# A change to a kernel

A Trainium2 kernel in Tile for eight cores. Each change is traced through the code before it is run; then its result is given, and at the end why.

## The inputs

From the reference program:

~~~python
kernel_name = 'mk_xattn_seq_d2_seqx_r4_f9a3ee'
~~~

The reference program's inputs, by name, type and shape, before any split over the cores:

~~~text
x: bfloat16 [128, 128, 256]
ctx_1024: bfloat16 [128, 128, 256]
mask_1x1xSxS2_fk1: bfloat16 [1, 1, 128, 128]
mask_Bx1x1xS2_fk0: bfloat16 [128, 1, 1, 128]
L0_xattn_mask: bfloat16 [256, 256]
L0_xattn_wq: bfloat16 [128, 16, 3]
L0_xattn_wk: bfloat16 [128, 16, 3]
L0_xattn_wv: bfloat16 [128, 16, 3]
L0_xattn_gamma: bfloat16 [128]
L0_xattn_beta: bfloat16 [128]
L1_xattn_mha1_wq: bfloat16 [256, 256]
L1_xattn_mha1_bq: bfloat16 [256]
L1_xattn_mha1_wk: bfloat16 [256, 256]
L1_xattn_mha1_bk: bfloat16 [256]
L1_xattn_mha1_wv: bfloat16 [256, 256]
L1_xattn_mha1_bv: bfloat16 [256]
L1_xattn_mha1_wo: bfloat16 [256, 256]
L1_xattn_mha1_bo: bfloat16 [256]
L1_xattn_mha2_wq: bfloat16 [256, 256]
L1_xattn_mha2_bq: bfloat16 [256]
L1_xattn_mha2_wk: bfloat16 [256, 256]
L1_xattn_mha2_bk: bfloat16 [256]
L1_xattn_mha2_wv: bfloat16 [256, 256]
L1_xattn_mha2_bv: bfloat16 [256]
L1_xattn_mha2_wo: bfloat16 [256, 256]
L1_xattn_mha2_bo: bfloat16 [256]
L1_xattn_ffn_w1: bfloat16 [256, 1024]
L1_xattn_ffn_b1: bfloat16 [1024]
L1_xattn_ffn_w2: bfloat16 [1024, 256]
L1_xattn_ffn_b2: bfloat16 [256]
L1_xattn_ln1_g: bfloat16 [256]
L1_xattn_ln1_b: bfloat16 [256]
L1_xattn_ln2_g: bfloat16 [256]
L1_xattn_ln2_b: bfloat16 [256]
L1_xattn_ln3_g: bfloat16 [256]
L1_xattn_ln3_b: bfloat16 [256]
~~~

## The kernel

This version passes the check below.

~~~python
from concourse import bass, mybir
from concourse.masks import make_identity
F32 = mybir.dt.float32
BF = mybir.dt.bfloat16
ACT = mybir.ActivationFunctionType
ALU = mybir.AluOpType
AX = mybir.AxisListType
NU = 8
LAG = 4
SHIFT2 = 30.0
SUM_LO, SUM_HI = 1e-30, 1e30
def input_shard_spec():
    ax = ("core_a", "core_b", "hbm")
    return {
        "x": (ax, None, None),
        "ctx_1024": (ax, None, None),
        "mask_Bx1x1xS2_fk0": (ax, None, None, None),
    }
class NS:
    pass
def bc(ap, n):
    return ap.unsqueeze(1).to_broadcast([128, n, ap.shape[1]])
def load_unit(tc, P, W, u, ins):
    nc = tc.nc
    ts = []
    for n, src in (("xp", "x"), ("cp", "ctx_1024")):
        t = P.io.tile([128, 2, 258], BF, name=n, bufs=2 if W.safe else {"xp": 4, "cp": 7}[n])
        nc.sync.dma_start(out=t[:, :, 1:257], in_=ins[src][bass.ds(2 * u, 2), :, :].rearrange("b c l -> c b l"))
        nc.gpsimd.tensor_copy(t[:, :, 0:258:257], t[:, :, 2:256:253])
        ts.append(t)
    return ts
def setup_a(tc, ins, P):
    nc = tc.nc
    W = NS()
    W.safe = False
    c = P.const
    m8 = c.tile([128, 8], F32, name="m8")
    nc.gpsimd.memset(m8[:], 1.0)
    nc.gpsimd.affine_select(out=m8[:], in_=m8[:], pattern=[[-16, 8]], compare_op=ALU.is_ge, fill=0.0, base=0, channel_multiplier=1)
    nc.gpsimd.affine_select(out=m8[:], in_=m8[:], pattern=[[16, 8]], compare_op=ALU.is_ge, fill=0.0, base=15, channel_multiplier=-1)
    W.ident = c.tile([128, 128], BF, name="ident")
    make_identity(nc, W.ident[:])
    wc = {}
    for n in ("wq", "wk", "wv"):
        wc[n] = c.tile([128, 16, 3], BF, name="w_c" + n)
        nc.scalar.dma_start(out=wc[n][:], in_=ins["L0_xattn_" + n][:, :, :])
    W.io0 = load_unit(tc, P, W, 0, ins)
    m0 = c.tile([128, 2, 256], BF, name="w_m0")
    nc.sync.dma_start(out=m0[:], in_=ins["L0_xattn_mask"][:, :].rearrange("(t p) k -> p t k", p=128))
    meo = c.tile([128, 2], F32, name="meo")
    W.me, W.mo = meo[:, 0:1], meo[:, 1:2]
    for n in ("wq", "wk", "wv"):
        wt = c.tile([128, 3, 128], BF, name="ct" + n)
        ps = P.ps.tile([128, 3, 128], BF, name="ps_w", tag="a")
        for t in range(3):
            ex = P.tmp.tile([128, 8, 16], BF, name="ex")
            nc.vector.tensor_tensor(out=ex[:], in0=bc(wc[n][:, :, t], 8), in1=m8[:].unsqueeze(2).to_broadcast([128, 8, 16]), op=ALU.mult)
            nc.tensor.transpose(ps[:, t, :], ex[:].rearrange("p g i -> p (g i)"), W.ident[:])
        nc.vector.tensor_copy(wt[:], ps[:])
        setattr(W, "c" + n, wt)
        if n == "wq":
            nc.vector.tensor_reduce(out=meo[:], in_=m8[:].rearrange("p (g e) -> p e g", e=2), axis=AX.X, op=ALU.add)
    e0 = c.tile([128, 2, 256], BF, name="e0")
    nc.scalar.activation(e0[:], m0[:], ACT.Exp, scale=-1e9)
    W.e0 = e0
    W.eps = {}
    for e in (1e-5, 1e-6):
        W.eps[e] = c.tile([128, 1], F32, name="eps%d" % len(W.eps))
        nc.vector.memset(W.eps[e][:], e)
    W.onec = c.tile([128, 1], BF, name="onec")
    nc.vector.memset(W.onec[:], 1.0)
    W.va0 = [c.tile([128, 4, 8, 17], BF, name="va0_%d" % i) for i in range(3)]
    W.va1 = [c.tile([128, 2, 16, 17], BF, name="va1_%d" % i) for i in range(3)]
    W.va2 = [c.tile([128, 2, 16, 17], BF, name="va2_%d" % i) for i in range(3)]
    for v in W.va0 + W.va1 + W.va2:
        nc.vector.memset(v[:, :, :, 16:17], 1.0)
    return W
def setup_b(tc, ins, P, W):
    nc = tc.nc
    c = P.const
    def load(name, shape, ap, eng):
        t = c.tile(shape, BF, name="w_" + name)
        eng.dma_start(out=t[:], in_=ap)
        return t
    W.g0 = load("g0", [128, 128], ins["L0_xattn_gamma"][:].unsqueeze(0).to_broadcast([128, 128]), nc.sync)
    W.b0 = load("b0", [128, 128], ins["L0_xattn_beta"][:].unsqueeze(0).to_broadcast([128, 128]), nc.sync)
    for n in ("wk", "wq", "wv", "wo"):
        setattr(W, "mha1" + n, load("mha1" + n, [128, 2, 256], ins["L1_xattn_mha1_" + n][:, :].rearrange("(t p) f -> p t f", p=128), nc.sync))
    rows = c.tile([28, 128], BF, name="vrows")
    names = ["mha1_bq", "mha1_bk", "mha1_bv", "mha2_bq", "mha2_bk", "mha2_bv", "ln1_g", "ln1_b", "ln2_g", "ln2_b"]
    r = 0
    W.col = {}
    for i, n in enumerate(names):
        nc.sync.dma_start(out=rows[r:r + 2, :], in_=ins["L1_xattn_" + n][:].rearrange("(t p) -> t p", p=128))
        W.col[n] = r
        r += 2
    nc.sync.dma_start(out=rows[r:r + 8, :], in_=ins["L1_xattn_ffn_b1"][:].rearrange("(t p) -> t p", p=128))
    W.col["ffn_b1"] = r
    mb = load("mb", [128, 128], ins["mask_1x1xSxS2_fk1"][0, 0, 0:1, :].to_broadcast([128, 128]), nc.sync)
    brow = c.tile([1, 3, 256], BF, name="brow")
    for i, n in enumerate(("mha1_bo", "mha2_bo", "ffn_b2")):
        nc.sync.dma_start(out=brow[:, i, :], in_=ins["L1_xattn_" + n][:].unsqueeze(0))
    m2 = load("m2", [16, 128], ins["mask_Bx1x1xS2_fk0"][:, 0, 0, :], nc.sync)
    for n in ("wk", "wq", "wv", "wo"):
        setattr(W, "mha2" + n, load("mha2" + n, [128, 2, 256], ins["L1_xattn_mha2_" + n][:, :].rearrange("(t p) f -> p t f", p=128), nc.sync))
    W.w1 = load("w1", [128, 2, 1024], ins["L1_xattn_ffn_w1"][:, :].rearrange("(t p) f -> p t f", p=128), nc.sync)
    W.w2 = load("w2", [128, 8, 256], ins["L1_xattn_ffn_w2"][:, :].rearrange("(t p) f -> p t f", p=128), nc.sync)
    W.g3 = load("g3", [128, 256], ins["L1_xattn_ln3_g"][:].unsqueeze(0).to_broadcast([128, 256]), nc.sync)
    W.b3 = load("b3", [128, 256], ins["L1_xattn_ln3_b"][:].unsqueeze(0).to_broadcast([128, 256]), nc.sync)
    ps = P.ps.tile([128, 28], BF, name="ps_v", tag="a")
    nc.tensor.transpose(ps[:], rows[:], W.ident[0:28, 0:28])
    W.cols = c.tile([128, 28], F32, name="cols")
    nc.vector.tensor_copy(W.cols[:], ps[:])
    colsb = c.tile([128, 28], BF, name="colsb")
    nc.vector.tensor_copy(colsb[:], W.cols[:])
    W.ones2 = c.tile([128, 128], BF, name="ones2")
    nc.vector.memset(W.ones2[:], 0.0)
    nc.vector.memset(W.ones2[0:1, :], 1.0)
    W.brows = c.tile([128, 3, 256], BF, name="brows")
    nc.vector.memset(W.brows[:], 0.0)
    for i, k in enumerate(("mha1", "mha2")):
        ps = P.ps.tile([1, 256], F32, name="ps_b", tag="a")
        cv = W.col[k + "_bv"]
        for t in range(2):
            nc.tensor.matmul(ps[:], colsb[:, cv + t:cv + t + 1], getattr(W, k + "wo")[:, t, :], start=(t == 0), stop=(t == 1))
        nc.vector.tensor_tensor(out=W.brows[0:1, i, :], in0=ps[:], in1=brow[:, i, :], op=ALU.add)
    nc.vector.tensor_copy(W.brows[0:1, 2, :], brow[:, 2, :])
    W.rg, W.rb = {}, {}
    for i, n in ((1, "ln1"), (2, "ln2")):
        W.rg[n] = load("rg" + n, [128, 256], ins["L1_xattn_%s_g" % n][:].unsqueeze(0).to_broadcast([128, 256]), nc.sync)
        t = load("rb" + n, [128, 256], ins["L1_xattn_%s_b" % n][:].unsqueeze(0).to_broadcast([128, 256]), nc.sync)
        ps = P.ps.tile([128, 256], F32, name="ps_r", tag="a")
        nc.tensor.matmul(ps[:], W.ones2[:], W.brows[:, i, :], start=True, stop=True)
        W.rb[n] = c.tile([128, 256], BF, name="rbb" + n)
        nc.vector.tensor_tensor(out=W.rb[n][:], in0=ps[:], in1=t[:], op=ALU.add)
    ps = P.ps.tile([128, 16], BF, name="ps_m2", tag="a")
    nc.tensor.transpose(ps[:], m2[:], W.ident[0:16, 0:16])
    W.m2c = c.tile([128, 16], F32, name="m2c")
    nc.vector.tensor_scalar(W.m2c[:], ps[:], -1e9, -SHIFT2, op0=ALU.mult, op1=ALU.add)
    W.mb = mb
    pieces = (-3992977408.0, -7012352.0, -10240.0)
    assert sum(pieces) == -4e9
    pid3 = c.tile([128, 4], F32, name="pid3")
    nc.gpsimd.iota(pid3[:], pattern=[[-32, 4]], base=0, channel_multiplier=1, allow_small_or_imprecise_dtypes=True)
    sel = c.tile([128, 3, 4], F32, name="sel")
    for i in range(3):
        nc.vector.tensor_scalar(sel[:, i, :], pid3[:], float(i), pieces[i], op0=ALU.is_equal, op1=ALU.mult)
    val = c.tile([128, 1], F32, name="val")
    nc.vector.tensor_reduce(out=val[:], in_=sel[:], axis=AX.XY, op=ALU.add)
    W.crow = c.tile([128, 512], BF, name="crow")
    nc.vector.memset(W.crow[:], 1.0)
    nc.vector.tensor_scalar(W.crow[:], W.crow[:], val[:], None, op0=ALU.mult)
    mm = c.tile([128, 1], F32, name="mm")
    nc.vector.tensor_reduce(out=mm[:], in_=mb[:], axis=AX.X, op=ALU.min)
    W.mmb = c.tile([128, 1], F32, name="mmb")
    nc.vector.tensor_scalar(W.mmb[:], mm[:], 1e9, None, op0=ALU.mult)
def rstd_of(nc, P, W, mv, n, eps):
    ln = P.st.tile([128, 4], F32, name="ln")
    nc.scalar.activation(ln[:, 0:n], mv[:, 0:n, 1], ACT.Ln, bias=W.eps[eps][:])
    rs = P.st.tile([128, 4], F32, name="rs")
    nc.scalar.activation(rs[:, 0:n], ln[:, 0:n], ACT.Exp, scale=-0.5)
    return rs
def masked_pair(nc, P, W, qf, shape, tag):
    qe = P.w.tile(shape, BF, name="qe" + tag)
    qo = P.w.tile(shape, BF, name="qo" + tag)
    nc.vector.tensor_scalar(qe[:], qf[:], W.me, None, op0=ALU.mult)
    nc.gpsimd.tensor_scalar(qo[:], qf[:], W.mo, 1.0, op0=ALU.mult, op1=ALU.mult)
    return qe, qo
def rc_of(P, W, u, o):
    if W.safe:
        return P.st.tile([128, 16], F32, name="src")[:]
    return P.rc[:, 96 * u + o:96 * u + o + 16]
def causal(nc, p, n):
    nc.gpsimd.affine_select(out=p, in_=p, pattern=[[0, n], [1, 128]], compare_op=ALU.is_ge, fill=0.0, base=0, channel_multiplier=-1)
def layer0(tc, P, W, u, ins):
    nc = tc.nc
    xp, cp = W.io0 if u is P.u0 else load_unit(tc, P, W, u, ins)
    psq = P.ps.tile([128, 2, 256], F32, name="psq", tag="a")
    for t in range(3):
        nc.tensor.matmul(psq[:], W.cwq[:, t, :], xp[:, :, t:t + 256], start=(t == 0), stop=(t == 2))
    qf = P.w.tile([128, 2, 256], BF, name="qf0")
    nc.scalar.copy(qf[:], psq[:])
    qe, qo = masked_pair(nc, P, W, qf, [128, 2, 256], "0")
    yield
    psk = P.ps.tile([128, 2, 256], F32, name="psk", tag="a")
    for t in range(3):
        nc.tensor.matmul(psk[:], W.cwk[:, t, :], cp[:, :, t:t + 256], start=(t == 0), stop=(t == 2))
    kf = P.w.tile([128, 2, 256], BF, name="kf0")
    nc.vector.tensor_copy(kf[:], psk[:])
    yield
    psv = P.ps.tile([128, 4, 128], F32, name="psv", tag="a")
    for b in range(2):
        for kt in range(2):
            for t in range(3):
                nc.tensor.matmul(psv[:, b * 2 + kt, :], cp[:, b, kt * 128 + t:kt * 128 + t + 128], W.cwv[:, t, :], start=(t == 0), stop=(t == 2))
    va = W.va0[0 if W.safe else u % 3]
    nc.scalar.copy(va[:, :, :, 0:16], psv[:].rearrange("p k (h d) -> p k h d", d=16))
    yield
    pt0, pt1 = {}, {}
    sc = float(8.0 ** -0.5)
    def scores0(b):
        ss = [P.ps2.tile([128, 2, 512], F32, name="s2", tag="s") for _ in range(2)]
        for e, q in ((0, qe), (1, qo)):
            for g in range(4):
                r = 32 * g
                nc.tensor.matmul(ss[g // 2][:, g % 2, e * 256:(e + 1) * 256], kf[r:r + 32, b, 0:128], q[r:r + 32, b, :], start=True, stop=True)
        for half in range(2):
            p = P.pt.tile([128, 4, 256], BF, name="pt0")
            nc.scalar.activation(p[:].rearrange("p (g e) q -> p g (e q)", g=2), ss[half][:], ACT.Exp, scale=sc)
            causal(nc, p[:, :, 0:128], 4)
            pt0[b, half] = p
    def scores1():
        ss = [P.ps2.tile([128, 2, 512], F32, name="s2", tag="s") for _ in range(2)]
        for b in range(2):
            for e, q in ((0, qe), (1, qo)):
                for g in range(4):
                    r = 32 * g
                    o = (b * 2 + e) * 128
                    nc.tensor.matmul(ss[g // 2][:, g % 2, o:o + 128], kf[r:r + 32, b, 128:256], q[r:r + 32, b, 128:256], start=True, stop=True)
        for half in range(2):
            p = P.pt.tile([128, 8, 128], BF, name="pt1")
            nc.scalar.activation(p[:].rearrange("p (g e) q -> p g (e q)", g=2), ss[half][:], ACT.Exp, scale=sc)
            causal(nc, p[:], 8)
            pt1[half] = p
    if not W.safe:
        scores1()
        yield
        yield
        scores0(0)
        yield
        yield
        scores0(1)
        yield
        yield
    xr = P.w.tile([128, 4, 128], F32, name="xr")
    mv = P.st.tile([128, 4, 2], F32, name="mv")
    bs = P.st.tile([128, 4, 6], F32, name="bs")
    for b in range(2):
        po = P.ps.tile([128, 16, 17], F32, name="po", tag="a")
        for qt in range(2):
            for h in range(8):
                if W.safe:
                    r, q = 32 * (h // 2), (qe, qo)[h % 2]
                    pT = safe_head(nc, P, W, q[r:r + 32, b, qt * 128:(qt + 1) * 128], kf[r:r + 32, b, :], W.M0[:, qt, :], sc)
                    for kt in range(2):
                        nc.tensor.matmul(po[:, qt * 8 + h, :], pT[:, kt, :], va[:, b * 2 + kt, h, :], start=(kt == 0), stop=(kt == 1))
                    continue
                half, ge = h // 4, h % 4
                o, m = qt * 8 + h, min(3, 8 - h)
                nc.tensor.matmul(po[:, o:o + m, :], pt0[b, half][:, ge, qt * 128:(qt + 1) * 128], va[:, b * 2, h:h + m, :], start=True, stop=(qt == 0))
                if qt == 1:
                    nc.tensor.matmul(po[:, o:o + m, :], pt1[half][:, (ge // 2) * 4 + b * 2 + ge % 2, :], va[:, b * 2 + 1, h:h + m, :], start=False, stop=True)
        psx = P.ps.tile([128, 2, 128], BF, name="psx", tag="a")
        for qt in range(2):
            nc.tensor.transpose(psx[:, qt, :], xp[:, b, 1 + qt * 128:129 + qt * 128], W.ident[:])
        rc = rc_of(P, W, u, 16 * b)
        nc.vector.reciprocal(rc, po[:, :, 16])
        on = P.w.tile([128, 16, 16], F32, name="on0")
        nc.vector.tensor_tensor(out=on[:], in0=po[:, :, 0:16], in1=rc.unsqueeze(2).to_broadcast([128, 16, 16]), op=ALU.mult)
        nc.vector.tensor_tensor(out=xr[:, 2 * b:2 * b + 2, :], in0=psx[:], in1=on[:].rearrange("p (t h) d -> p t (h d)", t=2), op=ALU.add)
        yield
        for qt in range(2):
            nc.vector.bn_stats(out=bs[:, 2 * b + qt, :], in_=xr[:, 2 * b + qt, :])
        for qt in range(2):
            nc.vector.bn_aggr(out=mv[:, 2 * b + qt, :], in_=bs[:, 2 * b + qt, :])
    yield
    rs = rstd_of(nc, P, W, mv, 4, 1e-5)
    yield
    z = P.w.tile([128, 4, 128], BF, name="z0")
    for i in range(4):
        nc.vector.tensor_scalar(z[:, i, :], xr[:, i, :], mv[:, i, 0:1], rs[:, i:i + 1], op0=ALU.subtract, op1=ALU.mult)
    x1 = P.l.tile([128, 4, 128], BF, name="x1")
    nc.vector.tensor_tensor(out=x1[:], in0=z[:], in1=bc(W.g0[:], 4), op=ALU.mult)
    nc.vector.tensor_tensor(out=x1[:], in0=x1[:], in1=bc(W.b0[:], 4), op=ALU.add)
    return x1, cp
def context(tc, P, W, cp):
    nc = tc.nc
    psc = P.ps.tile([128, 4, 128], BF, name="psc", tag="a")
    for b in range(2):
        for t in range(2):
            nc.tensor.transpose(psc[:, b * 2 + t, :], cp[:, b, 1 + t * 128:129 + t * 128], W.ident[:])
    cT = P.l.tile([128, 4, 128], BF, name="cT", bufs=2)
    nc.vector.tensor_copy(cT[:], psc[:])
    return cT
def mha(tc, P, W, u, k, xq, xkv, res=None):
    nc = tc.nc
    first = k == "mha1"
    wq, wk, wv, wo = (getattr(W, k + n) for n in ("wq", "wk", "wv", "wo"))
    xq4 = xq[:].rearrange("p (b t) c -> p b t c", b=2)
    xk4 = xkv[:].rearrange("p (b t) c -> p b t c", b=2)
    def proj(w, x4, bias, name):
        ps = P.ps.tile([128, 2, 2, 128], F32, name="psp", tag="a")
        for t in range(2):
            for dt in range(2):
                nc.tensor.matmul(ps[:, t, :, :], w[:, dt, t * 128:(t + 1) * 128], x4[:, :, dt, :], start=(dt == 0), stop=(dt == 1))
        o = P.w.tile([128, 2, 2, 128], BF, name=name)
        cb = W.col[k + bias]
        nc.vector.tensor_tensor(out=o[:].rearrange("p t b c -> p t (b c)"), in0=ps[:].rearrange("p t b c -> p t (b c)"),
                                in1=W.cols[:, cb:cb + 2].unsqueeze(2).to_broadcast([128, 2, 256]), op=ALU.add)
        return o
    qf = proj(wq, xq4, "_bq", "qf" + k)
    yield
    kf = proj(wk, xk4, "_bk", "kf" + k)
    qe, qo = masked_pair(nc, P, W, qf, [128, 2, 2, 128], k)
    yield
    psv = P.ps.tile([128, 2, 256], F32, name="psv1", tag="a")
    for b in range(2):
        for dt in range(2):
            nc.tensor.matmul(psv[:, b, :], xk4[:, b, dt, :], wv[:, dt, :], start=(dt == 0), stop=(dt == 1))
    if first:
        va = W.va1[0 if W.safe else u % 3]
        nc.scalar.copy(va[:, :, :, 0:16], psv[:].rearrange("p b (h d) -> p b h d", d=16))
    else:
        va = W.va2[0 if W.safe else u % 3]
        nc.scalar.copy(va[:, :, :, 0:16], psv[:].rearrange("p b (h d) -> p b h d", d=16))
    yield
    ats = []
    for b in range(2):
        pts = []
        if not W.safe:
            ss = [P.ps2.tile([128, 2, 512], F32, name="s2", tag="s") for _ in range(2)]
            if first:
                for g in range(4):
                    r = 32 * g
                    nc.tensor.matmul(ss[g // 2][:, g % 2, :], W.mb[r:r + 32, :], W.crow[r:r + 32, :], start=True, stop=False)
            for t in range(2):
                for e, q in ((0, qe), (1, qo)):
                    for g in range(4):
                        r = 32 * g
                        o = (t * 2 + e) * 128
                        nc.tensor.matmul(ss[g // 2][:, g % 2, o:o + 128], kf[r:r + 32, t, b, :], q[r:r + 32, t, b, :], start=not first, stop=(not first or (t == 1 and e == 1)))
            bias = W.mmb[:] if first else W.m2c[:, 2 * u + b:2 * u + b + 1]
            for half in range(2):
                p = P.pt.tile([128, 2, 4, 128], BF, name="ptm")
                nc.scalar.activation(p[:].rearrange("p g e q -> p g (e q)"), ss[half][:], ACT.Exp, scale=0.25, bias=bias)
                pts.append(p)
            yield
            yield
        po = P.ps.tile([128, 16, 17], F32, name="po1", tag="a")
        for h in range(16):
            t, g, e = h // 8, (h % 8) // 2, h % 2
            if W.safe:
                r, q = 32 * g, (qe, qo)[e]
                pT = safe_head(nc, P, W, q[r:r + 32, t, b, :], kf[r:r + 32, t, b, :], (W.M1 if first else W.M2[b])[:], 0.25)
                nc.tensor.matmul(po[:, h, :], pT[:, 0, :], va[:, b, h, :], start=True, stop=True)
                continue
            m = min(3, 16 - h)
            nc.tensor.matmul(po[:, h:h + m, :], pts[g // 2][:, g % 2, t * 2 + e, :], va[:, b, h:h + m, :], start=True, stop=True)
        rc = rc_of(P, W, u, (32 if first else 64) + 16 * b)
        nc.vector.reciprocal(rc, po[:, :, 16])
        at = P.w.tile([128, 16, 16], BF, name="at" + k)
        nc.vector.tensor_tensor(out=at[:], in0=po[:, :, 0:16], in1=rc.unsqueeze(2).to_broadcast([128, 16, 16]), op=ALU.mult)
        ats.append(at)
    yield
    psT = P.ps.tile([128, 4, 128], BF, name="psT", tag="a")
    for b in range(2):
        for t in range(2):
            nc.tensor.transpose(psT[:, b * 2 + t, :], ats[b][:, 8 * t:8 * t + 8, :].rearrange("p h d -> p (h d)"), W.ident[:])
    aT = P.w.tile([128, 4, 128], BF, name="aT" + k)
    nc.vector.tensor_copy(aT[:], psT[:])
    yield
    psy = P.ps.tile([128, 2, 256], F32, name="psy", tag="a")
    for b in range(2):
        if first:
            nc.tensor.matmul(psy[:, b, :], W.ones2[:], W.brows[:, 0, :], start=True, stop=False)
            for t in range(2):
                nc.tensor.matmul(psy[:, b, t * 128:(t + 1) * 128], xq[:, b * 2 + t, :], W.ident[:], start=False, stop=False)
        for t in range(2):
            nc.tensor.matmul(psy[:, b, :], aT[:, b * 2 + t, :], wo[:, t, :], start=(not first and t == 0), stop=(t == 1))
    z = yield from norm(tc, P, W, psy, "1" if first else "2", res)
    yield
    name = "ln1" if first else "ln2"
    psz = P.ps.tile([128, 2, 2, 128], BF, name="psz", tag="a")
    for b in range(2):
        for t in range(2):
            nc.tensor.transpose(psz[:, b, t, :], z[:, b, t * 128:(t + 1) * 128], W.ident[:])
    o = P.l.tile([128, 4, 128], BF, name="o" + name)
    o4 = o[:].rearrange("p (b t) c -> p b t c", b=2)
    cg, cb = W.col[name + "_g"], W.col[name + "_b"]
    for t in range(2):
        nc.vector.tensor_scalar(o4[:, :, t, :], psz[:, :, t, :], W.cols[:, cg + t:cg + t + 1], W.cols[:, cb + t:cb + t + 1], op0=ALU.mult, op1=ALU.add)
    rn = P.l.tile([128, 2, 256], BF, name="r" + name, bufs=3)
    nc.gpsimd.tensor_tensor(out=rn[:], in0=z[:], in1=bc(W.rg[name][:], 2), op=ALU.mult)
    nc.gpsimd.tensor_tensor(out=rn[:], in0=rn[:], in1=bc(W.rb[name][:], 2), op=ALU.add)
    return o, rn
def norm(tc, P, W, psy, tag, r):
    nc = tc.nc
    ys = P.w.tile([128, 2, 256], F32, name="ys")
    if r is None:
        nc.scalar.copy(ys[:], psy[:])
    else:
        nc.vector.tensor_tensor(out=ys[:], in0=psy[:], in1=r[:], op=ALU.add)
    yield
    bs = P.st.tile([128, 4, 6], F32, name="bs")
    mv = P.st.tile([128, 4, 2], F32, name="mv")
    for b in range(2):
        nc.vector.bn_stats(out=bs[:, b, :], in_=ys[:, b, :])
    for b in range(2):
        nc.vector.bn_aggr(out=mv[:, b, :], in_=bs[:, b, :])
    yield
    rs = rstd_of(nc, P, W, mv, 2, 1e-6)
    yield
    z = P.w.tile([128, 2, 256], BF, name="z" + tag)
    for b in range(2):
        nc.vector.tensor_scalar(z[:, b, :], ys[:, b, :], mv[:, b, 0:1], rs[:, b:b + 1], op0=ALU.subtract, op1=ALU.mult)
    return z
def ffn(tc, P, W, u, x2, r):
    nc = tc.nc
    x4 = x2[:].rearrange("p (b t) c -> p b t c", b=2)
    hT = P.w.tile([128, 8, 2, 128], BF, name="hT")
    cb = W.col["ffn_b1"]
    for mp in range(4):
        ps = P.ps.tile([128, 2, 2, 128], F32, name="psh", tag="a")
        for i in range(2):
            m = 2 * mp + i
            for dt in range(2):
                nc.tensor.matmul(ps[:, i, :, :], W.w1[:, dt, m * 128:(m + 1) * 128], x4[:, :, dt, :], start=(dt == 0), stop=(dt == 1))
        for i in range(2):
            m = 2 * mp + i
            if W.safe or u >= 4 or mp % 2 == 0:
                nc.scalar.activation(hT[:, m, :, :], ps[:, i, :, :], ACT.Relu, bias=W.cols[:, cb + m:cb + m + 1])
            else:
                nc.vector.tensor_scalar(hT[:, m, :, :], ps[:, i, :, :], W.cols[:, cb + m:cb + m + 1], 0.0, op0=ALU.add, op1=ALU.max)
        yield
    psy = P.ps.tile([128, 2, 256], F32, name="psy", tag="a")
    for b in range(2):
        for m in range(8):
            nc.tensor.matmul(psy[:, b, :], hT[:, m, b, :], W.w2[:, m, :], start=(m == 0), stop=(m == 7))
    z = yield from norm(tc, P, W, psy, "3", r)
    yield
    ot = P.w.tile([128, 514], BF, name="ofin")
    o = ot[:, 0:512].rearrange("p (b l) -> p b l", b=2)
    eng = nc.vector if W.safe or u >= NU - 3 else nc.gpsimd
    eng.tensor_tensor(out=o, in0=z[:], in1=bc(W.g3[:], 2), op=ALU.mult)
    eng.tensor_tensor(out=o, in0=o, in1=bc(W.b3[:], 2), op=ALU.add)
    return ot
def send(tc, P, u, o, out):
    nc = tc.nc
    n = o.shape[1]
    every = P.ev.tile([128, 8, n], BF, name="every%d" % n, tag="e")
    with tc.collective(replica_groups=[list(range(8))], shared_outs=[every[:]], sems=1, stream=u) as cc:
        (recv,) = cc.sems
        inc = cc.remote_dma_broadcast_einops(every[:], o, remote_sem=recv, repeat="R p f -> S p R f")
        cc.wait_inc(recv, inc, acquire=[every[:]])
    dst = out[:, :, :].rearrange("(r n) c l -> n c r l", r=8)
    for b in range(2):
        nc.sync.dma_start(out=dst[2 * u + b], in_=every[:, :, b * 256:(b + 1) * 256])
    return every
def good_parts(tc, P, W, ins, dst):
    nc = tc.nc
    n = 96 * NU
    ok = P.const.tile([128, 8], F32, name="okc")
    tri = P.tmp.tile([128, 2, 256], BF, name="tri", bufs=1)
    nc.gpsimd.memset(tri[:], 1.0)
    nc.gpsimd.affine_select(out=tri[:], in_=tri[:], pattern=[[128, 2], [-1, 256]], compare_op=ALU.is_ge, fill=0.0, base=0, channel_multiplier=1)
    j0 = P.tmp.tile([128, 2, 256], BF, name="j0", bufs=1)
    nc.vector.scalar_tensor_tensor(j0[:], W.e0[:], 1.0, tri[:], op0=ALU.mult, op1=ALU.is_equal, accum_out=ok[:, 0:1])
    nc.vector.memset(ok[:, 1:2], 0.0)
    mf = P.const.tile([128, 128], BF, name="w_mf")
    nc.sync.dma_start(out=mf[:], in_=ins["mask_1x1xSxS2_fk1"][0, 0, :, :])
    nc.vector.scalar_tensor_tensor(j0[:, 0, 0:128], mf[:], 1.0, W.mb[:], op0=ALU.mult, op1=ALU.is_equal, accum_out=ok[:, 2:3])
    junk = P.tmp.tile([128, n], F32, name="junkr")
    nc.vector.tensor_scalar(junk[:], P.rc[:], 1.0 / SUM_HI, 0.0, op0=ALU.is_ge, op1=ALU.add, accum_out=ok[:, 3:4])
    nc.vector.tensor_scalar(junk[:], P.rc[:], 1.0 / SUM_LO, 0.0, op0=ALU.is_le, op1=ALU.add, accum_out=ok[:, 4:5])
    tot = P.st.tile([128, 1], F32, name="tot")
    nc.vector.tensor_reduce(out=tot[:], in_=ok[:, 0:5], axis=AX.X, op=ALU.add)
    nc.vector.tensor_scalar(dst, tot[:].to_broadcast([128, 2]), float(2 * n + 5 * 128), None, op0=ALU.is_equal)
def good_count(tc, P, W, parts):
    nc = tc.nc
    ps = P.ps.tile([1, 8], F32, name="ps_g", tag="a")
    nc.tensor.matmul(ps[:], W.onec[:], parts, start=True, stop=True)
    sm = P.st.tile([1, 1], F32, name="sm")
    nc.vector.tensor_reduce(out=sm[:], in_=ps[:], axis=AX.X, op=ALU.add)
    cnt = P.const.tile([1, 1], mybir.dt.int32, name="cnt")
    nc.vector.tensor_copy(cnt[:], sm[:])
    return cnt
def safe_head(nc, P, W, q, k, mask, scale):
    n = k.shape[1]
    s = P.ps.tile([128, n], F32, name="ss", tag="s")
    nc.tensor.matmul(s[:], q, k, start=True, stop=True)
    lg = P.w.tile([128, n], F32, name="lg")
    nc.vector.scalar_tensor_tensor(lg[:], s[:], scale, mask, op0=ALU.mult, op1=ALU.add)
    mx = P.st.tile([128, 1], F32, name="mx")
    nc.vector.tensor_reduce(out=mx[:], in_=lg[:], axis=AX.X, op=ALU.max)
    nc.vector.tensor_scalar(lg[:], lg[:], mx[:], None, op0=ALU.subtract)
    p = P.w.tile([128, n], BF, name="sp")
    nc.scalar.activation(p[:], lg[:], ACT.Exp)
    pT = P.ps.tile([128, n // 128, 128], BF, name="spT", tag="t")
    for t in range(n // 128):
        nc.tensor.transpose(pT[:, t, :], p[:, t * 128:(t + 1) * 128], W.ident[:])
    o = P.w.tile([128, n // 128, 128], BF, name="pTs")
    nc.vector.tensor_copy(o[:], pT[:])
    return o
def safe_pass(tc, P, W, ins, out):
    nc = tc.nc
    W.safe = True
    W.M0 = P.const.tile([128, 2, 256], F32, name="M0")
    W.M1 = P.const.tile([128, 128], F32, name="M1")
    t0 = P.w.tile([128, 2, 256], BF, name="t0")
    nc.sync.dma_start(out=t0[:], in_=ins["L0_xattn_mask"][:, :].rearrange("(t p) k -> p t k", p=128))
    nc.vector.tensor_scalar(W.M0[:], t0[:], -1e9, None, op0=ALU.mult)
    t1 = P.w.tile([128, 128], BF, name="t1")
    nc.sync.dma_start(out=t1[:], in_=ins["mask_1x1xSxS2_fk1"][0, 0, :, :])
    nc.vector.tensor_scalar(W.M1[:], t1[:], -1e9, None, op0=ALU.mult)
    res = P.const.tile([128, 2 * NU, 256], BF, name="res")
    with tc.For_i(0, NU, 1) as i:
        W.M2 = []
        for b in range(2):
            t2 = P.w.tile([128, 128], BF, name="t2")
            nc.sync.dma_start(out=t2[:], in_=ins["mask_Bx1x1xS2_fk0"][bass.ds(2 * i + b, 1), 0, 0, :].to_broadcast([128, 128]))
            m = P.w.tile([128, 128], F32, name="M2")
            nc.vector.tensor_scalar(m[:], t2[:], -1e9, None, op0=ALU.mult)
            W.M2.append(m)
        g = body(tc, P, W, i, ins)
        try:
            while True:
                next(g)
        except StopIteration as e:
            nc.vector.tensor_copy(res[:, bass.ds(2 * i, 2), :], e.value[:, 0:512].rearrange("p (b l) -> p b l", b=2))
    for u in range(NU):
        send(tc, P, u, res[:, 2 * u:2 * u + 2, :].rearrange("p b l -> p (b l)"), out)
def unit(tc, P, W, u, ins, out):
    o = yield from body(tc, P, W, u, ins)
    yield
    last = u == NU - 1
    if last:
        good_parts(tc, P, W, ins, o[:, 512:514])
    every = send(tc, P, u, o[:] if last else o[:, 0:512], out)
    if last:
        P.cnt = good_count(tc, P, W, every[:, :, 512])
def body(tc, P, W, u, ins):
    x1, cp = yield from layer0(tc, P, W, u, ins)
    yield
    o1, r1 = yield from mha(tc, P, W, u, "mha1", x1, x1)
    cT = context(tc, P, W, cp)
    yield
    o2, r2 = yield from mha(tc, P, W, u, "mha2", o1, cT, r1)
    yield
    return (yield from ffn(tc, P, W, u, o2, r2))
def run(gens, lag, at_step):
    live, step = [], 0
    gens = list(gens)
    while gens or live:
        if step in at_step:
            at_step[step]()
        if gens and step % lag == 0:
            live.append(gens.pop(0))
        for g in list(live):
            try:
                next(g)
            except StopIteration:
                live.remove(g)
        step += 1
def kernel(tc, ins, outs):
    nc = tc.nc
    P = NS()
    with tc.sbuf_pool(name="const", bufs=1) as P.const:
        with (
            tc.sbuf_pool(name="tmp", bufs=2) as P.tmp,
            tc.sbuf_pool(name="io", bufs=4) as P.io,
            tc.sbuf_pool(name="w", bufs=2) as P.w,
            tc.sbuf_pool(name="l", bufs=4) as P.l,
            tc.sbuf_pool(name="st", bufs=12) as P.st,
            tc.sbuf_pool(name="pt", bufs=6) as P.pt,
            tc.sbuf_pool(name="ev", bufs=3) as P.ev,
            tc.psum_pool(name="ps", bufs=4) as P.ps,
            tc.psum_pool(name="ps2", bufs=2) as P.ps2,
        ):
            P.rc = P.const.tile([128, 96 * NU], F32, name="rcs")
            nc.scalar.preload_act_table_set("natural_log_exp_and_others")
            P.u0 = 0
            W = setup_a(tc, ins, P)
            gens = [unit(tc, P, W, u, ins, outs[0]) for u in range(NU)]
            run(gens, LAG, {4: lambda: setup_b(tc, ins, P, W)})
        good = nc.values_load(P.cnt[:], min_val=0, max_val=1024)
        with tc.If(good < 1024):
            with (
                tc.sbuf_pool(name="s_const", bufs=1) as P.const,
                tc.sbuf_pool(name="s_io", bufs=1) as P.io,
                tc.sbuf_pool(name="s_w", bufs=1) as P.w,
                tc.sbuf_pool(name="s_l", bufs=2) as P.l,
                tc.sbuf_pool(name="s_st", bufs=4) as P.st,
                tc.sbuf_pool(name="s_ev", bufs=2) as P.ev,
                tc.psum_pool(name="s_ps", bufs=2) as P.ps,
            ):
                P.u0 = None
                safe_pass(tc, P, W, ins, outs[0])
~~~

## The check

Each version is built for the chip and then run in the instruction-level simulator with its race detector on. The run must end, and the outputs must be finite and agree with the reference within bounds. A version can fail by a data race, a semaphore race, a deadlock, NaN or inf, wrong values, a read of memory that it has not written, or a refusal by the build. The simulator fills memory that was never written with NaN and refuses most reads of bytes that still belong to an earlier tile. Tile gives a tile its slot at its first write; tiles of one tag take their slots in the order in which the code first writes them, while other ready work may be reordered; a deadlock over slots is found when the kernel is built.

## Change 1, to the kernel above

~~~diff
--- before.py
+++ after.py
@@ -6,7 +6,7 @@
 ALU = mybir.AluOpType
 AX = mybir.AxisListType
 NU = 8
-LAG = 4
+LAG = 3
 SHIFT2 = 30.0
 SUM_LO, SUM_HI = 1e-30, 1e30
 def input_shard_spec():
~~~

### Trace

1. The diff has one hunk: `LAG = 4` becomes `LAG = 3`. It feeds only `run(gens, LAG, {4: ...})`, so unit u gets its first `next` at global step 3u instead of 4u. No shape, semaphore, operand or pool size changes. What moves is the code order of the units' accesses to every rotating tag (`xp`, `cp`, `qe0`, `x1`, `rln1`, PSUM tags `a` and `s`) and to the shared `va0/va1/va2`.

2. Local steps of a unit, counted by `yield`:
 - layer0: 0 load/psq/qe/qo; 1 psk/kf; 2 psv/va0; 3 scores1; 5 scores0(0); 7 scores0(1); 9 and 10 po/psx for b=0 and b=1; 12 rstd; 13 x1.
 - mha1: 14 qf; 15 kf; 16 va1; 17 and 19 scores; 19 and 21 po; 22 psT; 23 psy/ys; 26 z; 27 psz/o/rn, and in the same step `cT = context(...)`.
 - mha2: 28 to 41, with va2 at 30, r1 read at 37, and o2 at 41.
 - ffn: 42 to 50. send: 51.
 Within one global step, older units run first.

3. Does `setup_b` still precede its users? It runs at global step 4. Its first user is unit 0 at step 13 (`W.g0`). Closed by `at_step[step]()` standing ahead of the `next` calls.

4. Can a shared `va` be overwritten in code order before its reader? `W.va0[u % 3]` is written at local 2 and last read at local 10. Unit u+3 writes it at 9+2 = 11. va1 spans 16 to 21, with the next write at 25; va2 spans 30 to 35, with the next write at 39. All are ordered correctly, so no wrong values arise here.

5. `xp` has 4 slots. It is written at 0 and last read by the psx transposes at 10; unit u+4 writes at 12. In code order the slot is free by then.

6. `cp` has 7 slots for eight units: `{"xp": 4, "cp": 7}[n]`. Unit 0's tile is `W.io0`, allocated under the same name. Its last reader is `nc.tensor.transpose(psc[:, b * 2 + t, :], cp[:, b, ...])` in `context`, at local 27. Unit 7 now starts at step 21 and writes the eighth `cp` there. Units 0 to 6 still hold all seven slots, and the earliest release is unit 0's, at global step 27. With the old lag, unit 7 started at 28, one step after the release. So unit 7's load must wait for code that stands later.

7. Can reordering rescue that wait? Unit 0's `psc` transposes do not use unit 7's data, so the question is tag order. At step 22 unit 7 takes `psk = P.ps.tile(..., tag="a")`, whose first write is `nc.tensor.matmul(psk[:], W.cwk[:, t, :], cp[:, :, t:t + 256], ...)` and needs the eighth `cp`. At step 27 unit 0 takes `psc = P.ps.tile(..., tag="a")`. Tiles of one tag are first written in code order, so `psc` cannot take its slot before `psk` has taken one. The cycle is: eighth `cp` waits for `psc`'s transposes; `psc` waits behind unit 7's `psk` in tag `a`; `psk` waits for the eighth `cp`. Free PSUM slots do not help, because the order alone blocks. Unit 0 cannot even reach 27 on another path: its own `psy` (step 23) and `psz` (step 27) also carry tag `a` and stand after that `psk`.

8. Other tightened tags. `qe0` has 2 slots: unit 2 writes at step 6 while unit 0 reads at step 7. Unit 0's scores at step 7 use tag `s`, and unit 2 first uses tag `s` at step 9, so that wait resolves by reordering. `kf0`: unit 2 writes at step 7 after unit 0's read in the same step. `x1`: 13 to 23, four slots, next write at 25. `cT`: 27 to 30, two slots, next write at 33.

9. `rln1` has 3 slots: it is written at 27 and read at 37, while unit u+3 writes at 36. That is another inverted wait, but its dependant is only the GpSimd result that unit u+3 reads much later. No blocking line for unit u's step 37 is evident. It does not outrank step 7.

10. The `cp` cycle rests on counts fixed by the code (seven slots, eight units, starts at 3u), so it holds on every schedule. Slot deadlocks are found at the build, ahead of any data check. The values themselves stay ordered by step 4. The forecast is a deadlock over slots, formed by the eighth `cp`, unit 7's `psk` and unit 0's `psc`.

Verdict before the run: it deadlocks (chance of passing: 4 in 100).

### Result

The version deadlocked.

~~~text
concourse.bass_interp.DeadlockException: Deadlock detected!
Tile every512_4584 (needed by I-4586, InstRemoteDMABroadcastHostgenTriggerAnt from kernel.py::441) is waiting for a slot of tag 'e' of pool 'ev' (bufs=3); all of that tag's slots are held by every512_4102, every512_4302, every512_4474.
Tile cp_1468 (needed by I-1469, InstDMACopy from kernel.py::28) is waiting for a slot of tag 'cp' (without tag= or offset=, a tile's tag is its name) of pool 'io' (bufs=7); all of that tag's slots are held by cp_1173, cp_144, cp_270, cp_449, cp_576, cp_747, cp_944.
Tile x1_1854 (needed by I-1855, InstTensorTensor from kernel.py::273) is waiting for a slot of tag 'x1' (without tag= or offset=, a tile's tag is its name) of pool 'l' (bufs=4); all of that tag's slots are held by x1_1243, x1_1545, x1_765, x1_968.
If the tiles on a line above must be live at the same time, raise bufs= for their tag or give some of them another tag.
Core 0, ins I-1470, InstTensorCopy from kernel.py::29 deadlocked waiting for instruction I-1469, InstDMACopy from kernel.py::28 to complete in instruction I-1470
Core 0, ins I-1601, InstMatmult from kernel.py::187 deadlocked waiting for instruction I-1470, InstTensorCopy from kernel.py::29 to complete in instruction I-1601
Core 0, ins I-1601, InstMatmult from kernel.py::187 deadlocked waiting for instruction I-1469, InstDMACopy from kernel.py::28 to complete in instruction I-1601
Core 0, ins I-1602, InstMatmult from kernel.py::187 deadlocked waiting for instruction I-1470, InstTensorCopy from kernel.py::29 to complete in instruction I-1602
Core 0, ins I-1602, InstMatmult from kernel.py::187 deadlocked waiting for instruction I-1469, InstDMACopy from kernel.py::28 to complete in instruction I-1602
Core 0, ins I-1602, InstMatmult from kernel.py::187 deadlocked waiting for instruction I-1601, InstMatmult from kernel.py::187 to start in instruction I-1602
[cut]
~~~

## Trying a fix

Steps 6 and 7 found it: `cp_1468`, waiting behind seven holders in pool `io`, is the eighth `cp`; I-1601 is the `psk` matmul behind its load. The `x1` line follows, since unit 0's `psy` also stands behind `psk`. A repair supplies one `cp` slot per unit.

~~~diff
--- before.py
+++ after.py
@@ -25,5 +25,5 @@
     ts = []
     for n, src in (("xp", "x"), ("cp", "ctx_1024")):
-        t = P.io.tile([128, 2, 258], BF, name=n, bufs=2 if W.safe else {"xp": 4, "cp": 7}[n])
+        t = P.io.tile([128, 2, 258], BF, name=n, bufs=2 if W.safe else {"xp": 4, "cp": 8}[n])
         nc.sync.dma_start(out=t[:, :, 1:257], in_=ins[src][bass.ds(2 * u, 2), :, :].rearrange("b c l -> c b l"))
         nc.gpsimd.tensor_copy(t[:, :, 0:258:257], t[:, :, 2:256:253])
~~~

Eight slots for eight units leave no `cp` load waiting, so unit 7's `psk` can proceed and tag `a` advances to `psc`. The slot adds about 1 KiB; a count of the printed tiles gives roughly 206 of 208 KiB. Inverted waits remain on `qe0`, on `rln1` (step 36 against 37) and on `ys` near step 46, but none holds work its release needs. The main risks are space and a hidden slot wait. Chance of passing: 84 in 100.

The patched version passed the check.

The run confirms that one more `cp` slot removes the deadlock while `LAG = 3` stays, so the patch cures the fault for the check; the patched version was not run on a chip. No order is added and no overlap is given up; about 1 KiB of SBUF is. The inverted waits on `qe0`, `rln1` and `ys` did not deadlock in this run. The printed code shows no other place that had to be mended.

## Why change 1 failed

The rule that decides the case is the one the check states: tiles of one tag are first written in the order in which the code writes them. A slot request that stands in code before the release it needs is harmless only while neither the releasing work nor anything it depends on waits, through data or the order of a tag, for the requester or for work that needs it.

`LAG = 4` protected these lines: unit 7 started at 28, after the release at 27, so even seven slots were enough. With eight slots for eight units no `cp` load waits for a release at all, whatever the lag.

On a chip. The build stops while the instructions are being ordered, so no program exists and nothing reaches a chip.

The trace in hindsight. The trace reached the real cause. Steps 6 and 7 decided it, and both hold. Step 8's recount of `x1` holds as well (last read 23, next write 25); its appearance in the message fits a blocked reader, not a second shortage. The `every512` line is no separate shortage either: tag `e` keeps its three slots in the patched version, which passes. Step 9 left the `rln1` inversion open (write at 36, read at 37). The patched version keeps it, and the `qe0` inversion of step 8 (write at 6, read at 7), and passes, so neither closes a cycle there.

To carry over. When a stagger between software-pipelined units is shortened, recompute for each rotating tag the code step at which a slot is requested against the step of its last reader, and check whether that reader, or anything it depends on, stands behind the requester, or behind work that needs the requested slot, in the order of any tag.
